# A change to a kernel

A Trainium2 kernel in raw Bass. Each change is traced through the code before it is run; then its result is given, and at the end why.

## The inputs

The reference program's inputs, by name, type and shape:

~~~text
r_price: float32 [2048]
r_x_cat: int32 [26, 2048]
L0_rec_emb_tables: float32 [26, 12500, 64]
L0_rec_Wp: float32 [1, 64]
L0_rec_bp: float32 [64]
L0_rec_W1: float32 [64, 128]
L0_rec_b1: float32 [128]
L0_rec_W2: float32 [128, 64]
L0_rec_b2: float32 [64]
L0_rec_Wt1: float32 [415, 256]
L0_rec_bt1: float32 [256]
L0_rec_Wt2: float32 [256, 1]
L0_rec_bt2: float32 [1]
~~~

## The kernel

This version passes the check below.

~~~python
from contextlib import ExitStack
import concourse.bass as bass
from concourse import mybir
FIELDS, VOCAB, BATCH, D = 26, 12500, 2048, 64
BM1, BM2, TM1 = 128, 64, 256
P = 128
TILES = BATCH // P
SLOTS = FIELDS + 1
PAD = 32
QUAD = 32
GROUP = P // QUAD
HALF = P // 2
UNITS = 2
UNIT = HALF // UNITS
GROUPS = HALF // GROUP
ROUNDS = 4
RG = GROUPS // ROUNDS
SLABS = -(-SLOTS // GROUP)
BANK = 512
CHUNKS = [(0, 8), (8, 16), (16, 24), (24, 26)]
WARM = {TILES - 2: (0, 12, 4, 1, 1), TILES - 1: (0, 7, 3, 1, 1)}
TO_GRAM, TO_TOP = 4, 5
NPAIR = SLOTS * (SLOTS - 1) // 2
WP, BP, B1, B2, BT1, WT2, BT2 = 0, 1, 2, 3, 4, 6, 8
CONSTS = 9
def rec_kernel(nc, price, x_cat, table, consts, w1, w2, wt1_pairs, wt1_dense, out):
    fp32, i32, u32 = mybir.dt.float32, mybir.dt.int32, mybir.dt.uint32
    ALU, ACT = mybir.AluOpType, mybir.ActivationFunctionType
    with ExitStack() as ctx:
        def sb(name, shape, dt=fp32):
            return ctx.enter_context(nc.sbuf_tensor(name, shape, dt))
        def pb(name, shape):
            return ctx.enter_context(nc.psum_tensor(name, shape, fp32))
        def sem(name):
            return ctx.enter_context(nc.semaphore(name))
        raw_idx = sb("raw_idx", [P, TILES * FIELDS], i32)
        field_base = sb("field_base", [P, FIELDS], i32)
        last_base = sb("last_base", [P, FIELDS], i32)
        wrap = sb("wrap", [P, TILES * FIELDS])
        wrapped = sb("wrapped", [P, TILES * FIELDS])
        clamped = sb("clamped", [P, TILES * FIELDS])
        row_idx = sb("row_idx", [P, (TILES + 1) * FIELDS])
        tile_idx = sb("tile_idx", [P, FIELDS], u32)
        gathered = sb("gathered", [P, FIELDS * D])
        feats = sb("feats", [P, HALF, PAD])
        gram = sb("gram", [P, SLABS * P])
        ident = sb("ident", [P, P])
        price_bc = sb("price_bc", [P, BATCH])
        dense = sb("dense", [D, P])
        hidden = sb("hidden", [BM1, P])
        dense_out = sb("dense_out", [BM2, P])
        top = sb("top", [P, 2 * P])
        scores = sb("scores", [1, BATCH])
        consts_sb = sb("consts_sb", [P, CONSTS])
        w1_sb, w2_sb = sb("w1_sb", [D, BM1]), sb("w2_sb", [BM1, BM2])
        wt1p_sb, wt1d_sb = sb("wt1p_sb", [P, SLABS * TM1]), sb("wt1d_sb", [BM2, TM1])
        def const(col, part=slice(0, P)):
            return consts_sb[part, col:col + 1]
        ps_gram = [pb(f"ps_gram{i}", [P, 2 * BANK]) for i in range(2)]
        ps_trans = [pb(f"ps_trans{i}", [P, BANK]) for i in range(2)]
        ps_mlp = [pb(f"ps_mlp{i}", [P, BANK]) for i in range(2)]
        ps_top = [ps_mlp[m][:, 0:P] for m in range(2)]
        ps_hidden = ps_mlp[0][:, P:2 * P]
        ps_dense_out = ps_mlp[0][0:BM2, 2 * P:3 * P]
        ps_score = ps_mlp[1][0:1, P:2 * P]
        first_idx_loaded = sem("first_idx_loaded")
        idx_loaded = sem("idx_loaded")
        base_made = sem("base_made")
        idx_step = sem("idx_step")
        rows_made = sem("rows_made")
        small_loaded = sem("small_loaded")
        price_loaded = sem("price_loaded")
        pairs_loaded = sem("pairs_loaded")
        ident_zeroed = sem("ident_zeroed")
        ident_made = sem("ident_made")
        feats_zeroed = sem("feats_zeroed")
        tile_idx_set = [sem(f"tile_idx_set{c}") for c in range(len(CHUNKS))]
        chunk_gathered = [sem(f"chunk_gathered{c}") for c in range(len(CHUNKS))]
        chunk_transposed = [sem(f"chunk_transposed{c}") for c in range(len(CHUNKS))]
        trans_evac_dve = sem("trans_evac_dve")
        trans_evac_act = sem("trans_evac_act")
        dense_made = sem("dense_made")
        dense_slot_set = sem("dense_slot_set")
        hidden_summed = sem("hidden_summed")
        hidden_made = sem("hidden_made")
        dense_out_summed = sem("dense_out_summed")
        dense_out_made = sem("dense_out_made")
        gram_done = sem("gram_done")
        gram_evac_dve = sem("gram_evac_dve")
        gram_evac_act = sem("gram_evac_act")
        top_summed = [sem(f"top_summed{m}") for m in range(2)]
        top_made = sem("top_made")
        score_summed = sem("score_summed")
        score_stored = sem("score_stored")
        out_written = sem("out_written")
        rows = table.rearrange("f v d -> (f v) d")
        NC = len(CHUNKS)
        gram_to = gram[:, :].rearrange("p (j h g s) -> p h g j s", j=SLABS, h=2, g=GROUPS, s=GROUP)
        gram_from = [ps[:, :].rearrange("p (h g s j c) -> p h g s j c", h=2, g=RG, s=GROUP, j=PAD // GROUP, c=GROUP)
                     for ps in ps_gram]
        def evacuate_gram(copy, r, quads):
            last = None
            for s in quads:
                for c in range(GROUP):
                    last = copy(gram_to[QUAD * c:QUAD * (c + 1), :, RG * r:RG * (r + 1), :, s],
                                gram_from[r % 2][QUAD * s:QUAD * (s + 1), :, :, s, 0:SLABS, c])
            return last
        def evacuate_chunk(copy, c, q):
            f0, f1 = CHUNKS[c]
            n = (f1 - f0) // 2
            src = ps_trans[c % 2][:, 0:n * P].rearrange("p (k h b) -> p h b k", k=n, h=2)
            for h in range(2):
                last = copy(feats[D * h:D * (h + 1), :, 1 + f0 + q:f1 + q:2], src[D * q:D * (q + 1), h, :, :])
            return last
        def evacuate_unit_chunk(copy, c, kk):
            f0, f1 = CHUNKS[c]
            src = ps_trans[c % 2][:, :].rearrange("p (m q h b) -> p m q h b", m=BANK // P, q=2, h=2)
            for u in range(UNITS):
                slots = [s for s in range(f0 + kk, f1, 2) if s // (FIELDS // 2) == u]
                if not slots:
                    continue
                m0, n, f = (slots[0] - f0) // 2, len(slots), 1 + 2 * (slots[0] % (FIELDS // 2))
                for h in range(2):
                    dst = feats[D * h:D * (h + 1), UNIT * u:UNIT * (u + 1), f:f + 4 * n]
                    dst = dst.rearrange("p b (m r) -> p m r b", r=4)[:, :, 0:2, :]
                    last = copy(dst, src[D * kk:D * (kk + 1), m0:m0 + n, :, h, :])
            return last
        block = ctx.enter_context(nc.Block())
        @block.sync
        def _(sp):
            sp.dma_start(raw_idx[:, 0:FIELDS], x_cat[:, 0:FIELDS]).then_inc(first_idx_loaded, 16)
            sp.dma_start(raw_idx[:, FIELDS:], x_cat[:, FIELDS:]).then_inc(idx_loaded, 16)
            sp.dma_start(price_bc[:, :], price.rearrange("(o b) -> o b", o=1).to_broadcast([P, BATCH])).then_inc(price_loaded, 16)
            sp.dma_start(wt1p_sb[:, :], wt1_pairs).then_inc(pairs_loaded, 16)
            sp.wait_ge(score_stored, TILES + 1)
            sp.dma_start(out.rearrange("(o b) -> o b", o=1), scores[:, :]).then_inc(out_written, 16)
            sp.wait_ge(out_written, 16)
        @block.gpsimd
        def _(pool):
            pool.iota(field_base[:, :], pattern=[[VOCAB, FIELDS]], base=0, channel_multiplier=0).then_inc(base_made, 1)
            for q in range(2):
                pool.wait_ge(base_made, q + 1)
                pool.iota(last_base[HALF * q:HALF * (q + 1), :], pattern=[[0, UNITS], [2 * VOCAB, FIELDS // 2]],
                          base=q * VOCAB, channel_multiplier=0).then_inc(base_made, 1)
            pool.wait_ge(base_made, 3)
            pool.memset(ident[:, :], 0.0).then_inc(ident_zeroed, 1)
            pool.wait_ge(ident_zeroed, 1)
            pool.affine_select(out=ident[:, :], in_=ident[:, :], compare_op=ALU.not_equal, fill=1.0,
                               base=0, pattern=[[-1, P]], channel_multiplier=1).then_inc(ident_made, 1)
            with pool.Fori(0, TILES) as t:
                for c, (f0, f1) in enumerate(CHUNKS):
                    pool.wait_ge(tile_idx_set[c], t + 1)
                    pool.nop(nofuse=True)
                    for f in range(f0, f1):
                        pool.indirect_dma_start(out=gathered[:, f * D:(f + 1) * D], out_offset=None, in_=rows,
                                                in_offset=bass.IndirectOffsetOnAxis(ap=tile_idx[:, f:f + 1], axis=0))\
                            .then_inc(chunk_gathered[c], 16)
        @block.scalar
        def _(act):
            act.dma_start(consts_sb[:, :], consts).then_inc(small_loaded, 16)
            act.dma_start(w1_sb[:, :], w1).then_inc(small_loaded, 16)
            act.dma_start(w2_sb[:, :], w2).then_inc(small_loaded, 16)
            act.dma_start(wt1d_sb[:, :], wt1_dense).then_inc(small_loaded, 16)
            act.wait_ge(small_loaded, 16 * 4)
            act.wait_ge(price_loaded, 16)
            act.wait_ge(feats_zeroed, 1)
            act.wait_ge(rows_made, 3)
            act.sem_inc(trans_evac_act, 2)
            act.sem_inc(gram_evac_act, 2)
            act.sem_inc(score_stored, 1)
            def dense_features(dst, part, first, n, t):
                return nc.scalar.activation(dst, price_bc[part, bass.ds(t * P + first, n)], ACT.Identity,
                                            bias=const(BP, part), scale=const(WP, part))
            def odd_fields(c, t, next_indices=True, evacuate=evacuate_chunk):
                f0, f1 = CHUNKS[c]
                act.wait_ge(chunk_transposed[c], t + 1)
                if next_indices:
                    nc.scalar.copy(tile_idx[:, f0:f1], row_idx[:, bass.ds((t + 1) * FIELDS + f0, f1 - f0)])\
                        .then_inc(tile_idx_set[c], 1)
                evacuate(nc.scalar.copy, c, 1).then_inc(trans_evac_act, 1)
            def gram_round(r, t):
                act.wait_ge(gram_done, ROUNDS * t + r + 1)
                evacuate_gram(nc.scalar.copy, r, (2, 3)).then_inc(gram_evac_act, 1)
            def dense_parts(t):
                dense_features(dense[:, :], slice(0, D), 0, P, t).then_inc(dense_made, 1)
                dense_features(feats[0:D, :, 0], slice(0, D), 0, HALF, t).then_inc(dense_slot_set, 1)
                dense_features(feats[D:P, :, 0], slice(D, P), HALF, HALF, t).then_inc(dense_slot_set, 1)
            def hidden_relu(t):
                act.wait_ge(hidden_summed, t + 1)
                nc.scalar.activation(hidden[:, :], ps_hidden, ACT.Relu, bias=const(B1)).then_inc(hidden_made, 1)
            def dense_out_relu(t):
                act.wait_ge(dense_out_summed, t + 1)
                nc.scalar.activation(dense_out[:, :], ps_dense_out, ACT.Relu, bias=const(B2, slice(0, BM2)))\
                    .then_inc(dense_out_made, 1)
            def top_relu(t):
                act.wait_ge(top_summed[0], t + 1)
                nc.scalar.activation(top[:, 0:P], ps_top[0], ACT.Relu, bias=const(BT1)).then_inc(top_made, 1)
            def store_scores(t):
                act.wait_ge(score_summed, t + 1)
                nc.scalar.activation(scores[:, bass.ds(t * P, P)], ps_score, ACT.Identity,
                                     bias=const(BT2, slice(0, 1))).then_inc(score_stored, 1)
            def tile(t, first=False, next_evacuate=evacuate_chunk):
                dense_parts(t)
                odd_fields(1, t)
                hidden_relu(t)
                odd_fields(2, t)
                dense_out_relu(t)
                odd_fields(3, t)
                if not first:
                    store_scores(t - 1)
                for r in range(ROUNDS):
                    gram_round(r, t)
                odd_fields(0, t + 1, evacuate=next_evacuate)
                top_relu(t)
            odd_fields(0, 0)
            tile(0, first=True)
            with act.Fori(1, TILES - 2) as t:
                tile(t)
            tile(TILES - 2, next_evacuate=evacuate_unit_chunk)
            t = TILES - 1
            dense_parts(t)
            odd_fields(1, t, False, evacuate_unit_chunk)
            hidden_relu(t)
            dense_out_relu(t)
            store_scores(t - 1)
            for r in range(ROUNDS // 2):
                gram_round(r, t)
            odd_fields(2, t, False, evacuate_unit_chunk)
            odd_fields(3, t, False, evacuate_unit_chunk)
            for r in range(ROUNDS // 2, ROUNDS):
                gram_round(r, t)
            top_relu(t)
            store_scores(t)
        @block.vector
        def _(dve):
            steps = [0]
            def step(instruction):
                instruction.then_inc(idx_step, 1)
                steps[0] += 1
                dve.wait_ge(idx_step, steps[0])
            def clamp(a, b):
                step(nc.vector.tensor_scalar(wrap[:, a:b], raw_idx[:, a:b], 0.0, float(VOCAB), ALU.is_lt, ALU.mult))
                step(nc.vector.tensor_tensor(wrapped[:, a:b], wrap[:, a:b], raw_idx[:, a:b], ALU.add))
                step(nc.vector.tensor_scalar(clamped[:, a:b], wrapped[:, a:b], 0.0, float(VOCAB - 1), ALU.max, ALU.min))
            dve.wait_ge(first_idx_loaded, 16)
            clamp(0, FIELDS)
            dve.wait_ge(base_made, 3)
            for c, (f0, f1) in enumerate(CHUNKS):
                nc.vector.tensor_tensor(tile_idx[:, f0:f1], clamped[:, f0:f1], field_base[:, f0:f1], ALU.add)\
                    .then_inc(tile_idx_set[c], 1)
            dve.wait_ge(idx_loaded, 16)
            clamp(FIELDS, TILES * FIELDS)
            a, b = FIELDS, (TILES - 1) * FIELDS
            nc.vector.tensor_tensor(row_idx[:, a:b].rearrange("p (t f) -> p t f", f=FIELDS),
                                    clamped[:, a:b].rearrange("p (t f) -> p t f", f=FIELDS),
                                    field_base[:, :].rearrange("p (o f) -> p o f", o=1)
                                    .to_broadcast([P, TILES - 2, FIELDS]), ALU.add).then_inc(rows_made, 1)
            nc.vector.tensor_tensor(row_idx[:, b:b + FIELDS], clamped[:, b:b + FIELDS], last_base[:, :], ALU.add)\
                .then_inc(rows_made, 1)
            nc.vector.memset(row_idx[:, TILES * FIELDS:], 0.0).then_inc(rows_made, 1)
            nc.vector.memset(feats[:, :, :], 0.0).then_inc(feats_zeroed, 1)
            dve.wait_ge(feats_zeroed, 1)
            dve.wait_ge(small_loaded, 16 * 4)
            dve.sem_inc(trans_evac_dve, 2)
            dve.sem_inc(gram_evac_dve, 2)
            def even_fields(c, t, evacuate=evacuate_chunk):
                dve.wait_ge(chunk_transposed[c], t + 1)
                evacuate(nc.vector.tensor_copy, c, 0).then_inc(trans_evac_dve, 1)
            def gram_round(r, t):
                dve.wait_ge(gram_done, ROUNDS * t + r + 1)
                evacuate_gram(nc.vector.tensor_copy, r, (0, 1)).then_inc(gram_evac_dve, 1)
            def top_relu(t):
                dve.wait_ge(top_summed[1], t + 1)
                nc.vector.tensor_scalar(top[:, P:2 * P], ps_top[1], const(BT1 + 1), 0.0, ALU.add, ALU.max)\
                    .then_inc(top_made, 1)
            def tile(t, next_evacuate=evacuate_chunk):
                for c in range(1, NC):
                    even_fields(c, t)
                for r in range(ROUNDS):
                    gram_round(r, t)
                even_fields(0, t + 1, next_evacuate)
                top_relu(t)
            even_fields(0, 0)
            with dve.Fori(0, TILES - 2) as t:
                tile(t)
            tile(TILES - 2, evacuate_unit_chunk)
            t = TILES - 1
            even_fields(1, t, evacuate_unit_chunk)
            for r in range(ROUNDS // 2):
                gram_round(r, t)
            even_fields(2, t, evacuate_unit_chunk)
            even_fields(3, t, evacuate_unit_chunk)
            for r in range(ROUNDS // 2, ROUNDS):
                gram_round(r, t)
            top_relu(t)
        @block.tensor
        def _(pe):
            pe.wait_ge(ident_made, 1)
            pe.wait_ge(small_loaded, 16 * 4)
            pe.wait_ge(pairs_loaded, 16)
            def keep_warm(t, place, bank):
                if isinstance(t, int) and t in WARM and place > 0:
                    for _ in range(WARM[t][place - 1]):
                        nc.tensor.matmul(ps_trans[bank][:, 0:TM1], ident[:, :], wt1p_sb[:, 0:TM1], start=True, stop=True)
            def transpose_chunk(t, c):
                f0, f1 = CHUNKS[c]
                pe.wait_ge(trans_evac_dve, NC * t + c + 1)
                pe.wait_ge(trans_evac_act, NC * t + c + 1)
                keep_warm(t, c, c % 2)
                pe.wait_ge(chunk_gathered[c], 16 * (f1 - f0) * (t + 1))
                for k in range((f1 - f0) // 2):
                    f = f0 + 2 * k
                    last = nc.tensor.transpose(ps_trans[c % 2][:, k * P:(k + 1) * P],
                                               gathered[:, f * D:(f + 2) * D], ident[:, :])
                last.then_inc(chunk_transposed[c], 1)
            def hidden_layer(t):
                pe.wait_ge(dense_made, t + 1)
                nc.tensor.matmul(ps_hidden, w1_sb[:, :], dense[:, :], start=True, stop=True).then_inc(hidden_summed, 1)
            def dense_out_layer(t):
                pe.wait_ge(hidden_made, t + 1)
                nc.tensor.matmul(ps_dense_out, w2_sb[:, :], hidden[:, :], start=True, stop=True)\
                    .then_inc(dense_out_summed, 1)
            def gram_rounds(t, rounds, chunks):
                if chunks == NC and isinstance(t, int):
                    pe.wait_ge(trans_evac_dve, NC * t + NC + 1)
                    pe.wait_ge(trans_evac_act, NC * t + NC + 1)
                    keep_warm(t, TO_GRAM, 0)
                pe.wait_ge(trans_evac_dve, NC * t + chunks + 2)
                pe.wait_ge(trans_evac_act, NC * t + chunks + 2)
                pe.wait_ge(dense_slot_set, 2 * t + 2)
                for r in rounds:
                    pe.wait_ge(gram_evac_dve, ROUNDS * t + r + 1)
                    pe.wait_ge(gram_evac_act, ROUNDS * t + r + 1)
                    for g in range(RG):
                        for h in range(2):
                            at = (RG * r + g) * GROUP
                            group = feats[D * h:D * (h + 1), at:at + GROUP, :].rearrange("p s j -> p (s j)")
                            last = nc.tensor.matmul(ps_gram[r % 2][:, h * BANK + g * P:h * BANK + (g + 1) * P],
                                                    group, group, start=True, stop=True)
                    last.then_inc(gram_done, 1)
            def top_layer(t):
                for m in range(2):
                    if m == 0:
                        pe.wait_ge(dense_out_made, t + 1)
                    else:
                        pe.wait_ge(score_stored, t + 1)
                    nc.tensor.matmul(ps_top[m], wt1d_sb[:, m * P:(m + 1) * P], dense_out[:, :], start=True, stop=False)
                    if m == 0:
                        keep_warm(t, TO_TOP, 1)
                        pe.wait_ge(gram_evac_dve, ROUNDS * t + ROUNDS + 2)
                        pe.wait_ge(gram_evac_act, ROUNDS * t + ROUNDS + 2)
                    for j in range(SLABS):
                        last = nc.tensor.matmul(ps_top[m], wt1p_sb[:, j * TM1 + m * P:j * TM1 + (m + 1) * P],
                                                gram[:, j * P:(j + 1) * P], start=False, stop=(j == SLABS - 1))
                    last.then_inc(top_summed[m], 1)
            def score(t):
                pe.wait_ge(top_made, 2 * t + 2)
                for m in range(2):
                    last = nc.tensor.matmul(ps_score, const(WT2 + m), top[:, m * P:(m + 1) * P],
                                            start=(m == 0), stop=(m == 1))
                last.then_inc(score_summed, 1)
            def tile(t, first=False):
                transpose_chunk(t, 1)
                if not first:
                    score(t - 1)
                hidden_layer(t)
                transpose_chunk(t, 2)
                dense_out_layer(t)
                transpose_chunk(t, 3)
                gram_rounds(t, range(ROUNDS), NC)
                transpose_chunk(t + 1, 0)
                top_layer(t)
            transpose_chunk(0, 0)
            tile(0, first=True)
            with pe.Fori(1, TILES - 2) as t:
                tile(t)
            tile(TILES - 2)
            t = TILES - 1
            transpose_chunk(t, 1)
            score(t - 1)
            hidden_layer(t)
            dense_out_layer(t)
            gram_rounds(t, range(ROUNDS // 2), 2)
            transpose_chunk(t, 2)
            transpose_chunk(t, 3)
            gram_rounds(t, range(ROUNDS // 2, ROUNDS), NC)
            top_layer(t)
            score(t)
def pair_places():
    slot = [f + 1 for f in range(FIELDS)] + [0]
    places = []
    for a in range(SLOTS):
        for b in range(a + 1, SLOTS):
            i, j = sorted((slot[a], slot[b]))
            places.append((QUAD * (j % GROUP) + i, j // GROUP))
    return places
def kernel(**inputs):
    import numpy as _np
    import concourse.bacc as _bacc
    from concourse import mybir as _mybir
    from concourse.bass_utils import run_bass_kernel_spmd as _run
    x = {k: _np.asarray(v) for k, v in inputs.items()}
    wt1 = x["L0_rec_Wt1"]
    at = _np.array(pair_places())
    pairs = _np.zeros((P, SLABS, TM1), wt1.dtype)
    pairs[at[:, 0], at[:, 1]] = wt1[:NPAIR]
    consts = _np.zeros((P, CONSTS), wt1.dtype)
    for half in (0, D):
        consts[half:half + D, WP] = x["L0_rec_Wp"][0]
        consts[half:half + D, BP] = x["L0_rec_bp"]
    consts[:BM1, B1] = x["L0_rec_b1"]
    consts[:BM2, B2] = x["L0_rec_b2"]
    consts[:, BT1:BT1 + 2] = x["L0_rec_bt1"].reshape(2, P).T
    consts[:, WT2:WT2 + 2] = x["L0_rec_Wt2"].reshape(2, P).T
    consts[0, BT2] = x["L0_rec_bt2"][0]
    cat = x["r_x_cat"].reshape(FIELDS, TILES, P)
    idx = cat.transpose(2, 1, 0).copy()
    idx[:, -1] = cat[:, -1].reshape(FIELDS // 2, 2, 2, UNITS, UNIT).transpose(1, 2, 4, 3, 0).reshape(P, FIELDS)
    idx = idx.reshape(P, TILES * FIELDS)
    laid = {
        "price": x["r_price"],
        "x_cat": idx,
        "table": x["L0_rec_emb_tables"],
        "consts": consts,
        "w1": x["L0_rec_W1"], "w2": x["L0_rec_W2"],
        "wt1_pairs": pairs.reshape(P, SLABS * TM1), "wt1_dense": wt1[NPAIR:],
    }
    nc = _bacc.Bacc("TRN2", target_bir_lowering=False, num_devices=1)
    arrays, args = {}, []
    for name, a in laid.items():
        a = _np.ascontiguousarray(a)
        arrays[f"in_{name}"] = a
        args.append(nc.dram_tensor(f"in_{name}", a.shape, _mybir.dt.from_np(a.dtype), kind="ExternalInput").ap())
    out = nc.dram_tensor("out_0", (BATCH,), _mybir.dt.float32, kind="ExternalOutput").ap()
    rec_kernel(nc, *args, out)
    r = _run(nc, [arrays], core_ids=[0])
    return r.results[0]["out_0"]
~~~

## The check

Each version is built for the chip and then run in the instruction-level simulator with its race detector on. The run must end, and the outputs must be finite and agree with the reference within bounds. A version can fail by a data race, a semaphore race, a deadlock, NaN or inf, wrong values, a read of memory that it has not written, or a refusal by the build. The simulator fills memory that was never written with NaN and refuses most reads of bytes that still belong to an earlier tile.

## Change 1, to the kernel above

~~~diff
--- before.py
+++ after.py
@@ -10,20 +10,22 @@
 QUAD = 32
 GROUP = P // QUAD
 HALF = P // 2
-UNITS = 2
+UNITS = 4
 UNIT = HALF // UNITS
+BLOCKS = P // (2 * UNIT)
 GROUPS = HALF // GROUP
-ROUNDS = 4
+ROUNDS = UNITS
 RG = GROUPS // ROUNDS
 SLABS = -(-SLOTS // GROUP)
 BANK = 512
 CHUNKS = [(0, 8), (8, 16), (16, 24), (24, 26)]
+COMPLETE = [[u for u in range(UNITS) if f0 < -(-(u + 1) * FIELDS // BLOCKS) <= f1] for f0, f1 in CHUNKS]
 WARM = {TILES - 2: (0, 12, 4, 1, 1), TILES - 1: (0, 7, 3, 1, 1)}
 TO_GRAM, TO_TOP = 4, 5
 NPAIR = SLOTS * (SLOTS - 1) // 2
 WP, BP, B1, B2, BT1, WT2, BT2 = 0, 1, 2, 3, 4, 6, 8
 CONSTS = 9
-def rec_kernel(nc, price, x_cat, table, consts, w1, w2, wt1_pairs, wt1_dense, out):
+def rec_kernel(nc, price, x_cat, last_rows, table, consts, w1, w2, wt1_pairs, wt1_dense, out):
     fp32, i32, u32 = mybir.dt.float32, mybir.dt.int32, mybir.dt.uint32
     ALU, ACT = mybir.AluOpType, mybir.ActivationFunctionType
     with ExitStack() as ctx:
@@ -114,22 +116,33 @@
             return last
         def evacuate_unit_chunk(copy, c, kk):
             f0, f1 = CHUNKS[c]
-            src = ps_trans[c % 2][:, :].rearrange("p (m q h b) -> p m q h b", m=BANK // P, q=2, h=2)
+            src = ps_trans[c % 2][:, :].rearrange("p (m q h b) -> p m q h b", m=BANK // P, q=BLOCKS, h=2)
             for u in range(UNITS):
-                slots = [s for s in range(f0 + kk, f1, 2) if s // (FIELDS // 2) == u]
-                if not slots:
-                    continue
-                m0, n, f = (slots[0] - f0) // 2, len(slots), 1 + 2 * (slots[0] % (FIELDS // 2))
-                for h in range(2):
-                    dst = feats[D * h:D * (h + 1), UNIT * u:UNIT * (u + 1), f:f + 4 * n]
-                    dst = dst.rearrange("p b (m r) -> p m r b", r=4)[:, :, 0:2, :]
-                    last = copy(dst, src[D * kk:D * (kk + 1), m0:m0 + n, :, h, :])
+                runs = []
+                for s in range(f0 + kk, f1, 2):
+                    quads = [q for q in range(BLOCKS) if (BLOCKS * s + q) // FIELDS == u]
+                    if quads and runs and runs[-1][1] == quads:
+                        runs[-1][0].append(s)
+                    elif quads:
+                        runs.append(([s], quads))
+                for slots, quads in runs:
+                    m0, n, q0, q1 = (slots[0] - f0) // 2, len(slots), quads[0], quads[-1] + 1
+                    at = 1 + BLOCKS * slots[0] + q0 - FIELDS * u
+                    for h in range(2):
+                        dst = feats[D * h:D * (h + 1), UNIT * u:UNIT * (u + 1), :]
+                        if n > 1:
+                            dst = dst[:, :, at:at + 2 * BLOCKS * n].rearrange("p b (m r) -> p m r b", r=2 * BLOCKS)
+                            dst = dst[:, :, 0:q1 - q0, :]
+                        else:
+                            dst = dst[:, :, at:at + q1 - q0].rearrange("p b (m r) -> p m r b", m=1)
+                        last = copy(dst, src[D * kk:D * (kk + 1), m0:m0 + n, q0:q1, h, :])
             return last
         block = ctx.enter_context(nc.Block())
         @block.sync
         def _(sp):
             sp.dma_start(raw_idx[:, 0:FIELDS], x_cat[:, 0:FIELDS]).then_inc(first_idx_loaded, 16)
             sp.dma_start(raw_idx[:, FIELDS:], x_cat[:, FIELDS:]).then_inc(idx_loaded, 16)
+            sp.dma_start(last_base[:, :], last_rows).then_inc(idx_loaded, 16)
             sp.dma_start(price_bc[:, :], price.rearrange("(o b) -> o b", o=1).to_broadcast([P, BATCH])).then_inc(price_loaded, 16)
             sp.dma_start(wt1p_sb[:, :], wt1_pairs).then_inc(pairs_loaded, 16)
             sp.wait_ge(score_stored, TILES + 1)
@@ -138,11 +151,7 @@
         @block.gpsimd
         def _(pool):
             pool.iota(field_base[:, :], pattern=[[VOCAB, FIELDS]], base=0, channel_multiplier=0).then_inc(base_made, 1)
-            for q in range(2):
-                pool.wait_ge(base_made, q + 1)
-                pool.iota(last_base[HALF * q:HALF * (q + 1), :], pattern=[[0, UNITS], [2 * VOCAB, FIELDS // 2]],
-                          base=q * VOCAB, channel_multiplier=0).then_inc(base_made, 1)
-            pool.wait_ge(base_made, 3)
+            pool.wait_ge(base_made, 1)
             pool.memset(ident[:, :], 0.0).then_inc(ident_zeroed, 1)
             pool.wait_ge(ident_zeroed, 1)
             pool.affine_select(out=ident[:, :], in_=ident[:, :], compare_op=ALU.not_equal, fill=1.0,
@@ -219,16 +228,14 @@
             tile(TILES - 2, next_evacuate=evacuate_unit_chunk)
             t = TILES - 1
             dense_parts(t)
-            odd_fields(1, t, False, evacuate_unit_chunk)
-            hidden_relu(t)
-            dense_out_relu(t)
-            store_scores(t - 1)
-            for r in range(ROUNDS // 2):
-                gram_round(r, t)
-            odd_fields(2, t, False, evacuate_unit_chunk)
-            odd_fields(3, t, False, evacuate_unit_chunk)
-            for r in range(ROUNDS // 2, ROUNDS):
-                gram_round(r, t)
+            for c in range(1, NC):
+                odd_fields(c, t, False, evacuate_unit_chunk)
+                if c == 1:
+                    hidden_relu(t)
+                    dense_out_relu(t)
+                    store_scores(t - 1)
+                for r in COMPLETE[c]:
+                    gram_round(r, t)
             top_relu(t)
             store_scores(t)
         @block.vector
@@ -244,11 +251,11 @@
                 step(nc.vector.tensor_scalar(clamped[:, a:b], wrapped[:, a:b], 0.0, float(VOCAB - 1), ALU.max, ALU.min))
             dve.wait_ge(first_idx_loaded, 16)
             clamp(0, FIELDS)
-            dve.wait_ge(base_made, 3)
+            dve.wait_ge(base_made, 1)
             for c, (f0, f1) in enumerate(CHUNKS):
                 nc.vector.tensor_tensor(tile_idx[:, f0:f1], clamped[:, f0:f1], field_base[:, f0:f1], ALU.add)\
                     .then_inc(tile_idx_set[c], 1)
-            dve.wait_ge(idx_loaded, 16)
+            dve.wait_ge(idx_loaded, 32)
             clamp(FIELDS, TILES * FIELDS)
             a, b = FIELDS, (TILES - 1) * FIELDS
             nc.vector.tensor_tensor(row_idx[:, a:b].rearrange("p (t f) -> p t f", f=FIELDS),
@@ -285,13 +292,10 @@
                 tile(t)
             tile(TILES - 2, evacuate_unit_chunk)
             t = TILES - 1
-            even_fields(1, t, evacuate_unit_chunk)
-            for r in range(ROUNDS // 2):
-                gram_round(r, t)
-            even_fields(2, t, evacuate_unit_chunk)
-            even_fields(3, t, evacuate_unit_chunk)
-            for r in range(ROUNDS // 2, ROUNDS):
-                gram_round(r, t)
+            for c in range(1, NC):
+                even_fields(c, t, evacuate_unit_chunk)
+                for r in COMPLETE[c]:
+                    gram_round(r, t)
             top_relu(t)
         @block.tensor
         def _(pe):
@@ -376,14 +380,13 @@
                 tile(t)
             tile(TILES - 2)
             t = TILES - 1
-            transpose_chunk(t, 1)
-            score(t - 1)
-            hidden_layer(t)
-            dense_out_layer(t)
-            gram_rounds(t, range(ROUNDS // 2), 2)
-            transpose_chunk(t, 2)
-            transpose_chunk(t, 3)
-            gram_rounds(t, range(ROUNDS // 2, ROUNDS), NC)
+            for c in range(1, NC):
+                transpose_chunk(t, c)
+                if c == 1:
+                    score(t - 1)
+                    hidden_layer(t)
+                    dense_out_layer(t)
+                gram_rounds(t, COMPLETE[c], c + 1)
             top_layer(t)
             score(t)
 def pair_places():
@@ -415,11 +418,15 @@
     consts[0, BT2] = x["L0_rec_bt2"][0]
     cat = x["r_x_cat"].reshape(FIELDS, TILES, P)
     idx = cat.transpose(2, 1, 0).copy()
-    idx[:, -1] = cat[:, -1].reshape(FIELDS // 2, 2, 2, UNITS, UNIT).transpose(1, 2, 4, 3, 0).reshape(P, FIELDS)
+    last = cat[:, -1].reshape(FIELDS, 2, UNITS, UNIT).transpose(2, 0, 1, 3).reshape(FIELDS, BLOCKS, 2 * UNIT)
+    idx[:, -1] = last.transpose(1, 2, 0).reshape(P, FIELDS)
+    block = BLOCKS * _np.arange(FIELDS)[None, :] + _np.arange(P)[:, None] // (2 * UNIT)
+    last_rows = (block % FIELDS * VOCAB).astype(_np.int32)
     idx = idx.reshape(P, TILES * FIELDS)
     laid = {
         "price": x["r_price"],
         "x_cat": idx,
+        "last_rows": last_rows,
         "table": x["L0_rec_emb_tables"],
         "consts": consts,
         "w1": x["L0_rec_W1"], "w2": x["L0_rec_W2"],
~~~

### Trace

1. The hunks, in order.
 - Constants: `UNITS` 2→4 gives `UNIT` 16; `BLOCKS = 128/32 = 4`; `ROUNDS = UNITS = 4`, `GROUPS = 16`, so `RG` stays 4. New list `COMPLETE`.
 - New argument `last_rows`.
 - `evacuate_unit_chunk`: new split of `ps_trans` columns and new destination slices of `feats`.
 - sync: new DMA into `last_base`, on `idx_loaded`.
 - gpsimd: two iotas removed; wait on `base_made` 3→1.
 - scalar, vector and tensor: the last tile becomes `for c in range(1, NC)` with rounds from `COMPLETE[c]`; semaphores `gram_done`, `gram_evac_*`, `trans_evac_*`, `chunk_transposed`.
 - vector: waits `base_made` 1, `idx_loaded` 32.
 - host: the last tile's index layout, `last_rows`.

2. `COMPLETE` by hand. `-(-(u + 1) * FIELDS // BLOCKS)` is the ceiling of 26(u+1)/4: u=0: -26//4 = -7, so 7; u=1: 13; u=2: -78//4 = -20, so 20; u=3: 26. Against `f0 < x <= f1`: 7 falls in (0, 8), 13 in (8, 16), 20 in (16, 24), 26 in (24, 26). Hence `COMPLETE = [[0], [1], [2], [3]]`. Unit 0 is complete with chunk 0.

3. Is the new evacuation in bounds and legal? `src` factors 512 columns as m=4, q=4, h=2, b=16.
 - Chunk 0, even, u=0: slots 0, 2, 4 have all four quads, `at=1`, slice 1:25; slot 6 has quads 0,1 (blocks 24, 25), `at=25`, slice 25:27.
 - Slot 6 quads 2,3 go to u=1 at 1+24+2-26 = 1. Odd: slots 1, 3, 5 give 5:29; slot 7 goes to u=1 at 3.
 - Chunk 1, even, u=1: slots 8, 10, 12, `at=7`, slice 7:31, within 32. Odd 9, 11: 11:27. For u=2: slot 14 at 5, slots 13, 15 at 1:17.
 - Chunk 2: slots 16, 18 at 13:29; slot 17 at 17; slot 19 splits, 25:27 for u=2 and `at=1` for u=3; slots 20, 22 at 3:19; slots 21, 23 at 7:23.
 - Chunk 3: slot 24 at 19:23, slot 25 at 23:27.
 Together these cover columns 1..26 of every unit once. Both sides have a partition dim and three free dims, shape [64, n, quads, 16], with partitions from dim 0 starting at 0 or 64. No fault here.

4. Does `last_base` have a writer before its read? `sp.dma_start(last_base[:, :], last_rows).then_inc(idx_loaded, 16)` writes it; the vector engine does `dve.wait_ge(idx_loaded, 32)` before reading it for `row_idx`. Two DMAs share one semaphore, and the Trainium skill's DMA page warns that partial counts of two in-flight DMAs mix. Here the only wait asks for 32, the total of both, so both have landed. The shapes agree, [128, 26] int32, and `laid` places `last_rows` after `x_cat`, as the signature does. Closed.

5. Removed iotas and `base_made`: one increment remains, from the `field_base` iota. Pool and vector both wait for 1. No remaining wait asks for 2 or 3. The memset of `ident` still waits, and `affine_select` waits on `ident_zeroed`.

6. Host layout: block = 4·field + partition//32, row base is block % 26 · VOCAB. The `last` reshape puts (unit, field, half, 16) into (26, 4, 32), so flat block 26u+field matches, with h then b inside the 32. This is the order `src` reads.

7. Last tile, t = 15, counts on entry. `gram_done` has 4·15 = 60 after tiles 0..14. `gram_evac_dve` and `gram_evac_act` begin at 2 by `sem_inc` and hold 62. `trans_evac_*` begin at 2, gain 60 for tiles 0..14, and 1 for tile 15's chunk 0, which was evacuated at the end of tile 14: 63.

8. Which code runs round 0 of tile 15? In all three engines the loop is `for c in range(1, NC)`, so `COMPLETE[0]`, holding round 0, is never visited. `tile(TILES - 2)` does `transpose_chunk(t + 1, 0)` and the two engines evacuate that chunk, but every `gram_round` or `gram_rounds` in it uses t = 14. Nothing runs round 0 for t = 15. Would this give only a stale part of `gram`, or stop the run? The counts decide.

9. PE, c = 1. `transpose_chunk(15, 1)` waits 62 on both `trans_evac`, met. Chunk 1 is evacuated, giving 64. `gram_rounds(15, [1], 2)` waits `NC * t + chunks + 2` = 64, met; `dense_slot_set` 32, met by 16 tiles of 2. For r = 1 it waits `gram_evac_* >= 60 + 1 + 1 = 62`, met by tile 14. The matmuls into `ps_gram[1]` end with one `gram_done` increment: 61.

10. DVE, c = 1. After `even_fields(1, ...)`, `gram_round(1, 15)` waits `gram_done >= ROUNDS * t + r + 1` = 60+1+1 = 62. The value is 61. ACT reaches the same wait after `hidden_relu`, `dense_out_relu` and `store_scores(14)`. Both need another `gram_done`.

11. Can PE give it? Next is `transpose_chunk(15, 2)`: it needs `trans_evac_*` 63, and they hold 64, so it proceeds once chunk 2 is gathered (the indices were set in tile 14). It increments `chunk_transposed[2]`. Then `gram_rounds(15, [2], 3)` waits `trans_evac_dve >= 60 + 3 + 2 = 65`. That 65th increment comes from `even_fields(2, ...)`, which stands after DVE's blocked `gram_round(1, 15)`; ACT's `odd_fields(2, ...)` likewise. PE waits for DVE and ACT, and both wait for PE's `gram_done` 62. No other line increments `gram_done`. The cycle holds on every schedule, and sync waits for `score_stored` for ever.

12. Does anything fail sooner? Tiles 0..13 use unchanged code. Tile 14 uses the new evacuation only for chunk 0 of tile 15; its writes to `feats` come after each engine's wait for `gram_done` of round 3, so tile 14's matmuls have read `feats`. PE's round 1 of tile 15 reuses `ps_gram[1]` only after both engines' round 3 evacuation, by the 62 counts. Chunk 2's transposes reuse `ps_trans[0]` after count 63, which is chunk 0's evacuation. No earlier race or refusal appears.

13. Forecast: the skipped `COMPLETE[0]` leaves `gram_done` one short, and the last tile stops with PE, ACT and DVE waiting on one another. This is certain; the stale quarter of `gram` would matter only if the run ended. A deadlock is expected.

Verdict before the run: it deadlocks (chance of passing: 2 in 100).

### Result

The version deadlocked.

~~~text
DeadlockException: Deadlock detected!
simulate(): machine quiescent with 29 timeline(s) still parked — deadlock:
  core 0 I-1096: parked on SemWait { wait: SyncWait { sync_type: semaphore, id: 123, ant_name: Some("trans_evac_dve"), wait_mode: sem_ge_imm, wait_value: Some(65), wait_reg: None }, receive_overhead_ns: 12 }
  core 0 I-1167: parked on SemWait { wait: SyncWait { sync_type: semaphore, id: 96, ant_name: Some("barrier_Pool_Activation_PE_DVE_SP_gather"), wait_mode: sem_ge_imm, wait_value: Some(4), wait_reg: None }, receive_overhead_ns: 8 }
  core 0 I-452: parked on SemWait { wait: SyncWait { sync_type: semaphore, id: 131, ant_name: Some("gram_done"), wait_mode: sem_ge_imm, wait_value: Some(62), wait_reg: None }, receive_overhead_ns: 8 }
[cut]
~~~

## Trying a fix

Steps 8 to 11 found it: I-452 waits for `gram_done` 62 and I-1096 for `trans_evac_dve` 65, because round 0 of tile 15 is never visited. All three loops read `COMPLETE[1]`, so prepending `COMPLETE[0]` there supplies it to PE, ACT and DVE alike.

~~~diff
--- before.py
+++ after.py
@@ -21,4 +21,5 @@
 CHUNKS = [(0, 8), (8, 16), (16, 24), (24, 26)]
 COMPLETE = [[u for u in range(UNITS) if f0 < -(-(u + 1) * FIELDS // BLOCKS) <= f1] for f0, f1 in CHUNKS]
+COMPLETE[1] = COMPLETE[0] + COMPLETE[1]
 WARM = {TILES - 2: (0, 12, 4, 1, 1), TILES - 1: (0, 7, 3, 1, 1)}
 TO_GRAM, TO_TOP = 4, 5
~~~

Tile 15 now runs rounds 0 and 1 after chunk 1, then 2 and 3. `gram_done` reaches 61 to 64; `gram_evac_*` go from 62 to 66, which `top_layer` asks for. Round 2 needs 63, given by round 0. Chunk 1 is evacuated before either round, and later chunks write only units 2 and 3. The risk left is a layout or race fault in the new evacuation that the deadlock hid; hand checks show none. Chance of passing: 93 in 100.

The patched version passed the check.

The pass confirms that the missing round was what stopped the run; the patched version was not run on a chip. The patch cures the fault, since PE, ACT and DVE now all run round 0. It gives up one overlap: round 0 waits for chunk 1, although unit 0 is complete with chunk 0. Running `COMPLETE[0]` ahead of the loop on each of the three engines would be another place to mend.

## Why change 1 failed

The rule comes from the code: each wait on `gram_done` counts every round from the start, so every round of a tile must be run by PE, ACT and DVE. Before the change, `range(ROUNDS // 2)` and `range(ROUNDS // 2, ROUNDS)` named all four whatever the chunks held.

A chip would hang too: the code contains no other increment, and the Trainium skill's page on debugging hangs names unsatisfiable semaphore waits as a cause. No chip run is shown (not run).

The trace in hindsight. The forecast was right. Step 8 decided it, by setting `range(1, NC)` against the list of step 2; steps 9 to 11 derived the counts 62 and 65 that the message prints for `gram_done` and `trans_evac_dve`. The pass of the patched version, which leaves the new evacuation, the shared `idx_loaded` and the host layout as they were, supports steps 3 to 6 in the simulator.

To carry over. When a fixed schedule is replaced by a list per chunk, evaluate the list and check that the loop visits every entry, since one skipped round leaves a cumulative semaphore short for every later wait.
